# A change to a kernel

A Trainium2 kernel in Tile for eight cores. Each change is traced through the code before it is run; then its result is given, and at the end why.

## The inputs

From the reference program:

~~~python
kernel_name = 'mk_flamingo_gated_d1_seqx_r4_5eb448'
~~~

The reference program's inputs, by name, type and shape, before any split over the cores:

~~~text
x: bfloat16 [16, 128, 512]
ctx_2048: bfloat16 [16, 128, 512]
g_xattn: bfloat16 [1]
g_ffn: bfloat16 [1]
L0_xattn_Wq: bfloat16 [128, 128]
L0_xattn_bq: bfloat16 [128]
L0_xattn_Wk: bfloat16 [128, 128]
L0_xattn_bk: bfloat16 [128]
L0_xattn_Wv: bfloat16 [128, 128]
L0_xattn_bv: bfloat16 [128]
L0_xattn_Wo: bfloat16 [128, 128]
L0_xattn_bo: bfloat16 [128]
L0_ffn_W_up: bfloat16 [2048, 512]
L0_ffn_W_gate: bfloat16 [2048, 512]
L0_ffn_W_down: bfloat16 [512, 2048]
~~~

## The kernel

This version passes the check below.

~~~python
import numpy as np
import ml_dtypes
from concourse import bass, mybir
from concourse.kernels.custom_comms.operand import get_peer_info
from concourse.libnrt import ArmIdentity
F32 = mybir.dt.float32
BF16 = mybir.dt.bfloat16
I32 = mybir.dt.int32
ALU = mybir.AluOpType
ACTF = mybir.ActivationFunctionType
AX = mybir.AxisListType
CORES = ("core_a", "core_b", "hbm")
NB = 2
C = 128
T = 512
H = 8
HC = 16
EPS = 1e-5
QEPS = 1e-8
SAFE_SQ = (60.0 * 4.0) ** 2
def input_shard_spec():
    return {
        "x": (CORES, None, None),
        "ctx_2048": (CORES, None, None),
        "L0_ffn_W_up": (CORES, None),
        "L0_ffn_W_gate": (CORES, None),
        "L0_ffn_W_down": (None, CORES),
    }
def _constants():
    M = np.zeros((128, 2, 128), np.float32)
    for g in range(2):
        for j in range(4):
            for c in range(HC):
                o = 16 * (4 * g + j)
                M[o + c, g, 32 * j + c] = 1.0
                if c < 8:
                    M[o + c + 8, g, 32 * j + 16 + c] = -1.0
                else:
                    M[o + c - 8, g, 32 * j + 16 + c] = 1.0
    n = np.arange(128)
    SD = ((n[:, None] // 32 == n[None, :] // 32) & (n[:, None] % 16 == n[None, :] % 16)).astype(np.float32)
    ident = np.eye(128, dtype=np.float32)
    inv = (1.0 / 10000.0 ** (np.arange(0, HC, 2, dtype=np.float32) / HC)).astype(np.float32)
    f = np.arange(T, dtype=np.float32)[:, None] * inv[None, :]
    f = np.concatenate([f, f], axis=-1).astype(np.float32)
    CS = np.zeros((128, T), np.float32)
    for j in range(4):
        CS[32 * j : 32 * j + 16] = np.cos(f).T
        CS[32 * j + 16 : 32 * j + 32] = np.sin(f).T
    SUM = np.where(n[None, :] % 32 < 16, SD, 0.0)
    ROW = np.zeros((128, 2), np.float32)
    ROW[:, 0] = n % 32 < 16
    ROW[:, 1] = n % 32 == 16
    NS = (n[:, None] // 32 == np.arange(4)[None, :]).astype(np.float32)
    blk = np.concatenate([M.reshape(128, 256), CS, SD, ident, SUM, ROW, NS], axis=1)
    return blk.astype(ml_dtypes.bfloat16)
def kernel(tc, ins, outs):
    nc = tc.nc
    x, ctx = ins["x"], ins["ctx_2048"]
    out = outs[0]
    cblk = _constants()
    NCB = cblk.shape[1]
    cdram = nc.inline_tensor(cblk, name="kconst")
    from contextlib import ExitStack
    ET = mybir.EngineType
    with ExitStack() as es:
        es.enter_context(tc.manual_schedule(engines={ET.PE, ET.DVE, ET.Activation, ET.Pool}))
        sb = es.enter_context(tc.sbuf_pool(name="sb", bufs=1))
        pp = es.enter_context(tc.sbuf_pool(name="pp", bufs=2))
        ppp = es.enter_context(tc.sbuf_pool(name="ppp", bufs=6))
        ps_s = es.enter_context(tc.psum_pool(name="ps_s", bufs=2))
        ps_v = es.enter_context(tc.psum_pool(name="ps_v", bufs=1))
        ps_f = es.enter_context(tc.psum_pool(name="ps_f", bufs=3))
        def S(shape, dt, name, pool=None):
            return (pool or sb).tile(shape, dt, name=name)
        def F(shape=(128, 512), dt=F32):
            return ps_f.tile(list(shape), dt, name="f")
        def PVt(shape=(128, 512), dt=F32):
            return ps_v.tile(list(shape), dt, name="pv")
        wz = S([128, 512], BF16, "wz")
        nc.vector.memset(wz[:], 0.0)
        mhalf = S([128, 1], F32, "mhalf")
        nc.gpsimd.memset(mhalf[:], -0.5)
        groups = [list(range(8))]
        wall = [S([128, 8, 1024], BF16, f"wall{i}") for i in range(3)]
        allpart = S([1, 8, 3], F32, "allpart")
        allnm = S([128, 8, 2], F32, "allnm")
        wcm = tc.collective(
            replica_groups=groups, shared_outs=[w[:] for w in wall] + [allpart[:], allnm[:]], sems=5
        )
        xt = [S([128, T], BF16, f"x{b}") for b in range(NB)]
        ct = [S([128, T], BF16, f"c{b}") for b in range(NB)]
        kc = S([128, 1024], BF16, "kc")
        kc3 = S([128, NCB - 1024], BF16, "kc3")
        wsm = {k: S([128, 128], BF16, k) for k in ("Wk", "Wq", "Wv", "Wo")}
        wu_n = S([128, 2, T], BF16, "wu_n")
        wg_n = S([128, 2, T], BF16, "wg_n")
        wd_n = S([128, 4, 256], BF16, "wd_n")
        bias = {k: S([128, 1], BF16, k) for k in ("bk", "bq", "bv", "bo")}
        def load(dst, src, q=nc.sync):
            q.dma_start(out=dst, in_=src)
        wu_d = ins["L0_ffn_W_up"].rearrange("(a p) d -> p a d", p=128)
        load(kc[:, 0:256], cdram[:, 0:256], nc.scalar)
        load(ct[0][:], ctx[0], nc.scalar)
        load(bias["bk"][:], ins["L0_xattn_bk"][:].unsqueeze(1), nc.gpsimd)
        load(bias["bq"][:], ins["L0_xattn_bq"][:].unsqueeze(1), nc.gpsimd)
        load(xt[0][:], x[0])
        load(wsm["Wk"][:], ins["L0_xattn_Wk"][:, :])
        load(wsm["Wq"][:], ins["L0_xattn_Wq"][:, :])
        load(kc[:, 256:1024], cdram[:, 256:1024])
        load(wu_n[:, 0, :], wu_d[:, 0, :])
        load(wu_n[:, 1, :], wu_d[:, 1, :])
        load(xt[1][:], x[1])
        load(wsm["Wv"][:], ins["L0_xattn_Wv"][:, :])
        load(wg_n[:], ins["L0_ffn_W_gate"].rearrange("(a p) d -> p a d", p=128))
        load(wd_n[:], ins["L0_ffn_W_down"].rearrange("(a p) e -> p a e", p=128))
        load(wsm["Wo"][:], ins["L0_xattn_Wo"][:, :])
        load(ct[1][:], ctx[1])
        load(kc3[:], cdram[:, 1024:NCB])
        V = [S([128, 4, H, 32], BF16, f"V{b}") for b in range(NB)]
        for b in range(NB):
            nc.gpsimd.memset(V[b][:, :, :, 16:32], 0.0)
            nc.gpsimd.memset(V[b][:, :, :, 16:17], 1.0)
        ones = S([128, 128], F32, "ones")
        nc.gpsimd.memset(ones[:], 1.0)
        onesb = S([128, 1], BF16, "onesb")
        nc.gpsimd.memset(onesb[:], 1.0)
        cM = kc[:, 0:256]
        cCS = kc[:, 256:768]
        cSD = kc[:, 768:896]
        cI = kc[:, 896:1024]
        cSUM = kc3[:, 0:128]
        cROW = kc3[:, 128:130]
        cNS = kc3[:, 130:134]
        pw = PVt()
        def warm(n, cols=512):
            for _ in range(n):
                nc.tensor.matmul(pw[:, 0:cols], lhsT=wz[:, 0:128], rhs=wz[:, 0:cols])
        class LN:
            def __init__(self, src, dst):
                self.src, self.dst = src, dst
            def stats(self):
                st = S([128, 6], F32, "st", pp)
                self.mv = S([128, 2], F32, "mv", pp)
                ve = S([128, 1], F32, "ve", pp)
                self.rs = S([128, 1], F32, "rs", pp)
                nc.vector.bn_stats(out=st[:], in_=self.src)
                nc.vector.bn_aggr(out=self.mv[:], in_=st[:])
                nc.vector.tensor_scalar(ve[:], self.mv[:, 1:2], EPS, None, ALU.add)
                nc.gpsimd.tensor_tensor(self.rs[:], ve[:], mhalf[:], ALU.pow)
            def apply(self):
                nc.vector.tensor_scalar(self.dst, self.src, self.mv[:, 0:1], self.rs[:], ALU.subtract, ALU.mult)
        xn = [S([128, T], BF16, f"xn{b}") for b in range(NB)]
        Q = [S([128, 2, T], BF16, f"Q{b}") for b in range(NB)]
        K = [S([128, 2, T], BF16, f"K{b}") for b in range(NB)]
        wvT = S([128, 128], BF16, "wvT")
        woT = S([128, 128], BF16, "woT")
        wkT = S([128, 256], BF16, "wkT")
        wqT = S([128, 256], BF16, "wqT")
        bqk = S([128, 4], F32, "bqk")
        st_ = {}
        def prep(w, r):
            p = F()
            nc.tensor.matmul(p[:, 0:256], lhsT=wsm[w][:], rhs=cM)
            nc.scalar.activation(r[:], p[:, 0:256], ACTF.Copy)
        def biases():
            pb = F()
            for i, k in enumerate(("bq", "bk")):
                for g in range(2):
                    nc.tensor.matmul(pb[:, 2 * i + g : 2 * i + g + 1], lhsT=cM[:, 128 * g : 128 * g + 128], rhs=bias[k][:])
            return pb
        def transpose_w(w, dst):
            p = F((128, 128), BF16)
            nc.tensor.transpose(p[:], wsm[w][:], cI)
            nc.vector.tensor_copy(dst[:], p[:])
        def transpose_pe(w):
            p = st_["t"] = F((128, 128), BF16)
            nc.tensor.transpose(p[:], wsm[w][:], cI)
        def transpose_copy(dst):
            nc.vector.tensor_copy(dst[:], st_.pop("t")[:])
        def k_proj(b, g):
            p = st_["k", b, g] = F()
            nc.tensor.matmul(p[:], lhsT=wkT[:, 128 * g : 128 * g + 128], rhs=ct[b][:])
        def k_rope(b, g):
            kr = st_["kr", b, g] = S([128, T], BF16, "kr", pp)
            nc.vector.scalar_tensor_tensor(kr[:], st_.pop(("k", b, g))[:], bqk[:, 2 + g : 3 + g], cCS, ALU.add, ALU.mult)
        def k_sum(b, g):
            p = st_["s", b, g] = F()
            nc.tensor.matmul(p[:], lhsT=cSD, rhs=st_.pop(("kr", b, g))[:])
        def k_copy(b, g, act=False):
            p = st_.pop(("s", b, g))
            if act:
                nc.scalar.activation(K[b][:, g, :], p[:], ACTF.Copy)
            else:
                nc.vector.tensor_copy(K[b][:, g, :], p[:])
        def k_rope_half(h):
            p = st_["k", 0, 0]
            if h == 0:
                st_["kr", 0, 0] = S([128, T], BF16, "kr", pp)
            c = slice(256 * h, 256 * h + 256)
            nc.vector.scalar_tensor_tensor(st_["kr", 0, 0][:, c], p[:, c], bqk[:, 2:3], cCS[:, c], ALU.add, ALU.mult)
        def k_sum_half(h):
            c = slice(256 * h, 256 * h + 256)
            p = st_["s", h] = F()
            nc.tensor.matmul(p[:, 0:256], lhsT=cSD, rhs=st_["kr", 0, 0][:, c])
        def k_copy_half(h, act):
            p = st_.pop(("s", h))
            c = slice(256 * h, 256 * h + 256)
            if act:
                nc.scalar.activation(K[0][:, 0, c], p[:, 0:256], ACTF.Copy)
            else:
                nc.vector.tensor_copy(K[0][:, 0, c], p[:, 0:256])
        def q_proj(b, g):
            p = st_["q", b, g] = take()
            nc.tensor.matmul(p[:], lhsT=wqT[:, 128 * g : 128 * g + 128], rhs=xn[b][:])
        def q_rope(b, g):
            nc.vector.scalar_tensor_tensor(
                Q[b][:, g, :], st_.pop(("q", b, g))[:], bqk[:, g : g + 1], cCS, ALU.add, ALU.mult
            )
        def idle(n):
            st_["d"] = F()
            nc.tensor.matmul(st_["d"][:, 0:n], lhsT=wz[:, 0:128], rhs=wz[:, 0:n])
        def take():
            return st_.pop("d") if "d" in st_ else F()
        def v_proj(b):
            p = st_["v", b] = take()
            for sc in range(4):
                nc.tensor.matmul(p[:, 128 * sc : 128 * sc + 128], lhsT=ct[b][:, 128 * sc : 128 * sc + 128], rhs=wvT[:])
        def v_copy(b):
            nc.vector.tensor_copy(V[b][:, :, :, 0:16], st_.pop(("v", b))[:].rearrange("p (s h c) -> p s h c", s=4, h=H))
        att = [S([128, 4, H, HC], BF16, f"att{b}") for b in range(NB)]
        def unit(u):
            b, r = divmod(u, 16)
            g, r = divmod(r, 8)
            return (b, g) + divmod(r, 4)
        def score_mm(u, dsts):
            b, g, pr, sc = unit(u)
            for jj in range(2):
                j = 2 * pr + jj
                nc.tensor.matmul(
                    dsts[jj],
                    lhsT=K[b][32 * j : 32 * j + 32, g, 128 * sc : 128 * sc + 128],
                    rhs=Q[b][32 * j : 32 * j + 32, g, :],
                )
        def scores(u):
            s = st_["sc", u] = ps_s.tile([128, 2, 512], F32, name="sc")
            score_mm(u, [s[:, 0, :], s[:, 1, :]])
        def exps(u):
            P = st_["P", u] = S([128, 2, T], BF16, "P", ppp)
            nc.scalar.activation(P[:], st_.pop(("sc", u))[:], ACTF.Exp, scale=0.25)
        def pv_mm(u, P, PV):
            b, g, pr, sc = unit(u)
            for jj in range(2):
                j = 2 * pr + jj
                for t in range(4):
                    nc.tensor.matmul(
                        PV[:, t, j, :],
                        lhsT=P[:, jj, 128 * t : 128 * t + 128],
                        rhs=V[b][:, sc, 4 * g + j, :],
                        start=(pr, sc, jj, t) == (0, 0, 0, 0),
                        stop=(pr, sc, jj, t) == (1, 3, 1, 3),
                        skip_group_check=True,
                    )
        def pv(u, keep=0):
            b, g, pr, sc = unit(u)
            def zeros():
                if keep:
                    nc.tensor.matmul(
                        st_["PVt"][:, 0:keep], lhsT=wz[:, 0:128], rhs=wz[:, 0:keep],
                        start=False, stop=False, skip_group_check=True,
                    )
            if (pr, sc) == (0, 0):
                st_["PVt"] = PVt()
                st_["PV"] = st_["PVt"][:].rearrange("p (t j c) -> p t j c", t=4, j=4)
            if (pr, sc) == (1, 3):
                zeros()
            pv_mm(u, st_.pop(("P", u)), st_["PV"])
            if (pr, sc) != (1, 3):
                zeros()
        def norm_from(b, g, PV):
            rec = S([128, 4, 4, 1], F32, "rec", pp)
            nc.vector.reciprocal(rec[:], PV[:, :, :, 16:17])
            nc.vector.tensor_tensor(
                att[b][:, :, 4 * g : 4 * g + 4, :],
                PV[:, :, :, 0:16],
                rec[:].to_broadcast([128, 4, 4, 16]),
                ALU.mult,
            )
        def norm(b, g):
            norm_from(b, g, st_.pop("PV"))
        wsh = (wu_n, wg_n, wd_n)
        part = S([128, 4], F32, "part")
        junk = S([128, 1024], BF16, "junk")
        def wabs_up(a):
            nc.scalar.activation(junk[:, 0:512], wu_n[:, a, :], ACTF.Abs, accum_out=part[:, 3 * a : 3 * a + 1])
        def wabs_dve(i):
            nc.vector.tensor_reduce(
                part[:, i : i + 1], wsh[i][:].rearrange("p a d -> p (a d)"), AX.X, ALU.add, apply_absolute_value=True
            )
        part1 = S([1, 3], F32, "part1")
        def part_add():
            nc.vector.tensor_tensor(part[:, 0:1], part[:, 0:1], part[:, 3:4], ALU.add)
        def part_sum():
            p = st_["ps"] = F()
            nc.tensor.matmul(p[0:1, 0:3], lhsT=ones[:, 0:1], rhs=part[:, 0:3])
        def part_gather():
            nc.vector.tensor_copy(part1[:], st_.pop("ps")[0:1, 0:3])
            inc = wcc.remote_dma_broadcast_einops(allpart[:], part1[:], remote_sem=wcc.sems[3], repeat="R p f -> S p R f")
            wcc.wait_inc(wcc.sems[3], inc, acquire=[allpart[:]])
        scl = S([128, 3], F32, "scl")
        th = S([128, 3], F32, "th")
        nth = S([128, 3], F32, "nth")
        su2 = S([128, 1], F32, "su2")
        def scales():
            pq = F()
            nc.tensor.matmul(pq[:, 0:24], lhsT=ones[0:1, :], rhs=allpart[:].rearrange("p r f -> p (r f)"))
            tot = S([128, 3], F32, "tot")
            nc.vector.tensor_reduce(tot[:], pq[:, 0:24].rearrange("p (r f) -> p f r", f=3), AX.X, ALU.add)
            nc.vector.tensor_scalar(scl[:], tot[:], 1.0 / (2048 * 512), QEPS, ALU.mult, ALU.add)
            nc.vector.tensor_scalar(nth[:], scl[:], -0.5, None, ALU.mult)
            nc.vector.tensor_scalar(th[:], scl[:], 0.5, None, ALU.mult)
            nc.vector.tensor_scalar(su2[:], scl[:, 0:1], 0.5, None, ALU.mult)
        wq_loc = [S([128, 1024], BF16, f"wl{i}") for i in range(3)]
        def quant_t(i, part_):
            w = wsh[i]
            if part_ == 0:
                st_["w", i] = F((128, 1024), BF16)
            p = st_["w", i]
            if i < 2:
                pv_ = p[:].rearrange("p (k e) -> p k e", k=4)
                a = part_
                for k in range(4):
                    nc.tensor.transpose(pv_[:, k, 128 * a : 128 * a + 128], w[:, a, 128 * k : 128 * k + 128], cI)
            else:
                pv_ = p[:].rearrange("p (h d) -> p h d", h=2)
                for a in (2 * part_, 2 * part_ + 1):
                    for hh in range(2):
                        nc.tensor.transpose(pv_[:, hh, 128 * a : 128 * a + 128], w[:, a, 128 * hh : 128 * hh + 128], cI)
        def quant_neg(i):
            p = st_["w", i]
            ng = st_["ng"] = S([128, 1024], BF16, "ng", pp)
            nc.vector.tensor_scalar(ng[:], p[:], nth[:, i : i + 1], -1.0, ALU.is_lt, ALU.mult)
        def quant_pos(i):
            p = st_.pop(("w", i))
            ng = st_.pop("ng")
            nc.vector.scalar_tensor_tensor(wq_loc[i][:], p[:], th[:, i : i + 1], ng[:], ALU.is_gt, ALU.add)
        def wgather(i):
            inc = wcc.remote_dma_broadcast_einops(
                wall[i][:], wq_loc[i][:], remote_sem=wcc.sems[i], repeat="R p f -> S p R f"
            )
            wcc.wait_inc(wcc.sems[i], inc, acquire=[wall[i][:]])
        wu = wall[0][:].rearrange("p r (k e) -> p r k e", k=4)
        wg = wall[1][:].rearrange("p r (k e) -> p r k e", k=4)
        wd = wall[2][:].rearrange("p r (h d) -> p r h d", h=2)
        g2 = S([128, 2], BF16, "g2")
        tg = S([128, 2], F32, "tg")
        fsc = S([128, 2], F32, "fsc")
        def small_loads():
            nc.gpsimd.dma_start(out=g2[:, 0:1], in_=ins["g_xattn"][:].unsqueeze(0).to_broadcast([128, 1]))
            nc.gpsimd.dma_start(out=g2[:, 1:2], in_=ins["g_ffn"][:].unsqueeze(0).to_broadcast([128, 1]))
            for k in ("bv", "bo"):
                nc.gpsimd.dma_start(out=bias[k][:], in_=ins["L0_xattn_" + k][:].unsqueeze(1))
        def fscale():
            fin = S([128, 2], F32, "fin")
            nc.vector.tensor_tensor(fin[:, 0:1], scl[:, 0:1], scl[:, 1:2], ALU.mult)
            nc.vector.tensor_scalar(fin[:, 1:2], fin[:, 0:1], scl[:, 2:3], 0.5, ALU.mult, ALU.mult)
            nc.vector.tensor_tensor(fsc[:, 0:1], fin[:, 1:2], tg[:, 1:2], ALU.mult)
            nc.vector.tensor_scalar(fsc[:, 1:2], scl[:, 1:2], scl[:, 2:3], tg[:, 1:2], ALU.mult, ALU.mult)
        xb = [S([128, T], F32, f"xb{b}") for b in range(NB)]
        def residual_bias():
            pbo = F()
            nc.tensor.matmul(pbo[:, 0:1], lhsT=woT[:], rhs=bias["bv"][:])
            bo2 = S([128, 1], F32, "bo2")
            nc.vector.scalar_tensor_tensor(bo2[:], pbo[:, 0:1], 1.0, bias["bo"][:], ALU.mult, ALU.add)
            bo3 = S([128, 1], F32, "bo3")
            nc.vector.tensor_tensor(bo3[:], bo2[:], tg[:, 0:1], ALU.mult)
            for b in range(NB):
                nc.gpsimd.tensor_scalar(xb[b][:], xt[b][:], bo3[:], None, ALU.add)
        x1 = [S([128, T], F32, f"x1{b}") for b in range(NB)]
        xn2T = [S([128, 4, 128], BF16, f"xn2T{b}") for b in range(NB)]
        def post(b, P1):
            p = P1((128, 4, 128), BF16)
            for t in range(4):
                nc.tensor.transpose(p[:, t, :], att[b][:, t, :, :].rearrange("p h c -> p (h c)"), cI)
            aT = S([128, T], BF16, "aT", pp)
            nc.vector.tensor_copy(aT[:], p[:].rearrange("p t c -> p (t c)"))
            yield
            po = P1()
            nc.tensor.matmul(po[:], lhsT=woT[:], rhs=aT[:])
            nc.vector.scalar_tensor_tensor(x1[b][:], po[:], tg[:, 0:1], xb[b][:], ALU.mult, ALU.add)
            xn2 = S([128, T], BF16, "xn2", pp)
            ln = LN(x1[b][:], xn2[:])
            ln.stats()
            yield
            ln.apply()
            yield
            p = P1((128, 4, 128), BF16)
            for k in range(4):
                nc.tensor.transpose(p[:, k, :], xn2[:, 128 * k : 128 * k + 128], cI)
            nc.vector.tensor_copy(xn2T[b][:], p[:])
            yield
        ob = [S([128, T], BF16, f"ob{b}") for b in range(NB)]
        class FFN:
            def __init__(self, b, last):
                self.b, self.H, self.last = b, {}, last
                self.acc = None
            def ug_pieces(self, q):
                def alloc():
                    u_ = ps_s.tile([128, 512], F32, name="sc") if self.last else F()
                    g_ = F()
                    self.U, self.G = u_[:], g_[:]
                def piece(m, i):
                    if m == 0 and i == 0:
                        alloc()
                    W, dst = ((wu, self.U), (wg, self.G))[m]
                    r, hh = 2 * q + i // 2, i % 2
                    for k in range(4):
                        nc.tensor.matmul(
                            dst[:, 128 * i : 128 * i + 128],
                            lhsT=W[:, r, k, 128 * hh : 128 * hh + 128],
                            rhs=xn2T[self.b][:, k, :],
                            start=(k == 0),
                            stop=(k == 3),
                        )
                    if m == 0 and i == 3:
                        if self.last:
                            self.A = S([128, 512], BF16, "Sl", pp)
                            nc.scalar.activation(self.A[:], self.U, ACTF.Silu, scale=scl[:, 0:1])
                        else:
                            self.Th = S([128, 512], F32, "Th", pp)
                            nc.scalar.activation(self.Th[:], self.U, ACTF.Tanh, scale=su2[:])
                    if m == 1 and i == 1 and not self.last:
                        self.A = S([128, 512], F32, "A", pp)
                        nc.vector.scalar_tensor_tensor(self.A[:], self.Th[:], 1.0, self.U, ALU.add, ALU.mult)
                    if m == 1 and i == 3:
                        Hh = self.H[q] = S([128, 512], BF16, f"Hh{q}", pp)
                        nc.vector.tensor_tensor(Hh[:], self.A[:], self.G, ALU.mult)
                return [lambda m=m, i=i: piece(m, i) for m in range(2) for i in range(4)]
            def down_pieces(self, q):
                def piece(i, h):
                    if self.acc is None:
                        self.acc = [F((128, 256)), PVt((128, 256))] if self.last else [F()]
                    r, hh = 2 * q + i // 2, i % 2
                    w = 512 // len(self.acc)
                    nc.tensor.matmul(
                        self.acc[h][:], lhsT=self.H[q][:, 128 * i : 128 * i + 128], rhs=wd[:, r, hh, w * h : w * h + w],
                        start=(q == 0 and i == 0), stop=(q == 3 and i == 3),
                    )
                    if q == 3 and i == 3:
                        nc.vector.scalar_tensor_tensor(
                            ob[self.b][:, w * h : w * h + w], self.acc[h][:], fsc[:, self.last : self.last + 1],
                            x1[self.b][:, w * h : w * h + w], ALU.mult, ALU.add,
                        )
                if not self.last:
                    return [lambda i=i: piece(i, 0) for i in range(4)]
                order = [(i, h) for h in range(2) for i in range(4)] if q == 3 else [(i, h) for i in range(4) for h in range(2)]
                return [lambda i=i, h=h: piece(i, h) for i, h in order]
        idf = S([128, 128], F32, "idf")
        sq = {(b, i): S([128, 2, T], BF16, f"sq{b}{i}") for b in range(NB) for i in range(2)}
        nm = S([128, 2], F32, "nm")
        flag = S([1, 1], I32, "flag")
        def square(b, i, eng):
            src = (Q, K)[i][b]
            eng.tensor_tensor(sq[b, i][:], src[:], src[:], ALU.mult)
        def norms(b):
            if b == 0:
                st_["nn"] = F()
            pn = st_["nn"][:, 0:128].rearrange("p (i b g t h) -> p i b g t h", i=2, b=2, g=2, t=4)
            for i in range(2):
                for g in range(2):
                    for t in range(4):
                        nc.tensor.matmul(
                            pn[:, i, b, g, t, :], lhsT=sq[b, i][:, g, 128 * t : 128 * t + 128], rhs=cNS,
                            start=(b, i, g, t) == (0, 0, 0, 0), stop=(b, i, g, t) == (1, 1, 1, 3), skip_group_check=True,
                        )
        def norm_gather():
            nc.vector.tensor_reduce(nm[:], st_.pop("nn")[:, 0:128].rearrange("p (i f) -> p i f", i=2), AX.X, ALU.max)
            nc.vector.tensor_scalar(nm[:], nm[:], 1e18, None, ALU.min)
            inc = wcc.remote_dma_broadcast_einops(allnm[:], nm[:], remote_sem=wcc.sems[4], repeat="R p f -> S p R f")
            wcc.wait_inc(wcc.sems[4], inc, acquire=[allnm[:]])
        def guard():
            gm = S([128, 2], F32, "gm")
            nc.vector.tensor_reduce(gm[:], allnm[:].rearrange("p r i -> p i r"), AX.X, ALU.max)
            pt = F()
            for i in range(2):
                nc.tensor.matmul(pt[0:1, 128 * i : 128 * i + 128], lhsT=gm[:, i : i + 1], rhs=idf[:])
            qk = S([1, 2], F32, "qk")
            nc.vector.tensor_reduce(qk[:], pt[0:1, 0:256].rearrange("p (a b) -> p a b", a=2), AX.X, ALU.max)
            safe = S([1, 1], F32, "safe")
            nc.vector.tensor_scalar(safe[:], qk[:, 0:1], qk[:, 1:2], SAFE_SQ, ALU.mult, ALU.is_le)
            nc.vector.tensor_scalar(flag[:], safe[:], -1.0, 1.0, ALU.mult, ALU.add)
        Qs = S([128, T], BF16, "Qs")
        mxw = S([128, 4, 128], BF16, "mxw")
        def exact_max(b, g):
            p = F()
            nc.tensor.matmul(p[:], lhsT=cSUM, rhs=Q[b][:, g, :])
            nc.vector.tensor_copy(Qs[:], p[:])
            nc.vector.tensor_scalar(K[b][:, g, :], K[b][:, g, :], cROW[:, 0:1], cROW[:, 1:2], ALU.mult, ALU.add)
            nc.vector.memset(mxw[:], 0.0)
            for j in range(4):
                for t in range(4):
                    p = F()
                    nc.tensor.matmul(
                        p[:],
                        lhsT=Qs[32 * j : 32 * j + 32, 128 * t : 128 * t + 128],
                        rhs=K[b][32 * j : 32 * j + 32, g, :],
                    )
                    mt = S([128, 1], F32, "mt", pp)
                    nc.vector.tensor_reduce(mt[:], p[:], AX.X, ALU.max)
                    nc.vector.tensor_scalar(mxw[:, t, 32 * j + 16 : 32 * j + 17], mt[:], -1.0, None, ALU.mult)
            p = F()
            for t in range(4):
                nc.tensor.matmul(p[:, 128 * t : 128 * t + 128], lhsT=mxw[:, t, :], rhs=cI)
            nc.vector.tensor_tensor(Q[b][:, g, :], Qs[:], p[:], ALU.add)
        def run(gen):
            for _ in gen:
                pass
        warm(5)
        ln0 = LN(xt[0][:], xn[0][:])
        ln0.stats()
        wcc = wcm.__enter__()
        small_loads()
        nc.gpsimd.tensor_copy(idf[:], cI)
        prep("Wk", wkT)
        warm(1)
        prep("Wq", wqT)
        q0 = ps_s.tile([128, 512], F32, name="sc")
        k0 = ps_s.tile([128, 512], F32, name="sc")
        st_["k", 0, 0] = k0
        st_["q", 0, 0] = q0
        nc.tensor.matmul(k0[:], lhsT=wkT[:, 0:128], rhs=ct[0][:])
        pb = biases()
        nc.vector.tensor_copy(bqk[:], pb[:, 0:4])
        warm(1)
        ln0.apply()
        k_rope_half(0)
        wabs_up(0)
        nc.tensor.matmul(q0[:], lhsT=wqT[:, 0:128], rhs=xn[0][:])
        q_rope(0, 0)
        k_sum_half(0)
        k_copy_half(0, True)
        wabs_up(1)
        transpose_pe("Wv")
        warm(1)
        k_rope_half(1)
        scores(0)
        transpose_copy(wvT)
        k_sum_half(1)
        ln1 = LN(xt[1][:], xn[1][:])
        k_copy_half(1, False)
        f0, f1 = FFN(0, 0), FFN(1, 1)
        fill = {u: [] for u in range(33)}
        cols = {u: 0 for u in range(33)}
        COLS = {k_proj: 512, k_sum: 512, q_proj: 512, v_proj: 512, quant_t: 512, norms: 64}
        def at(u, fn, *a):
            fill[u].append(lambda: fn(*a))
            cols[u] += COLS.get(fn, 0)
        def tanh_g():
            nc.scalar.activation(tg[:], g2[:], ACTF.Tanh)
        po0 = post(0, F)
        at(0, v_proj, 0); at(0, v_copy, 0); at(0, wabs_dve, 1)
        at(1, k_proj, 0, 1); at(1, k_rope, 0, 1)
        at(2, wabs_dve, 2); at(2, part_add)
        at(3, q_proj, 0, 1)
        at(4, part_sum); at(4, part_gather); at(4, q_rope, 0, 1); at(4, tanh_g)
        at(5, k_sum, 0, 1); at(5, k_copy, 0, 1); at(5, quant_t, 0, 0); at(5, ln1.stats)
        at(6, quant_t, 0, 1); at(6, scales); at(6, quant_neg, 0); at(6, square, 0, 1, nc.gpsimd)
        at(7, transpose_pe, "Wo"); at(7, transpose_copy, woT); at(7, ln1.apply)
        at(8, norm, 0, 0); at(8, quant_pos, 0); at(8, wgather, 0); at(8, square, 0, 0, nc.gpsimd)
        at(9, idle, 512); at(9, v_proj, 1)
        at(10, k_proj, 1, 0); at(10, k_rope, 1, 0); at(10, v_copy, 1); at(10, residual_bias)
        at(11, q_proj, 1, 0); at(11, q_rope, 1, 0)
        at(12, k_sum, 1, 0); at(12, k_copy, 1, 0)
        at(13, k_proj, 1, 1); at(13, k_rope, 1, 1); at(13, quant_t, 1, 0)
        at(14, quant_t, 1, 1); at(14, quant_neg, 1); at(14, quant_pos, 1); at(14, wgather, 1)
        at(15, k_sum, 1, 1)
        at(16, norm, 0, 1); at(16, k_copy, 1, 1)
        at(17, idle, 512); at(17, q_proj, 1, 1); at(17, next, po0)
        at(18, next, po0); at(18, q_rope, 1, 1)
        at(19, quant_t, 2, 0)
        at(20, quant_t, 2, 1); at(20, next, po0); at(20, square, 1, 1, nc.gpsimd); at(20, square, 1, 0, nc.gpsimd)
        at(21, next, po0); at(21, quant_neg, 2); at(21, quant_pos, 2); at(21, wgather, 2); at(21, fscale)
        at(24, norm, 1, 0)
        at(28, norms, 0); at(28, norms, 1); at(28, norm_gather)
        cols[18] += 512; cols[21] += 512
        pieces = []
        for q in range(4):
            pieces += f0.ug_pieces(q)
        for slot in range(22, 32):
            for _ in range(3 if slot < 25 else 2):
                fill[slot].append(pieces.pop(0))
                cols[slot] += 512
        for u in range(32):
            exps(u)
            if u + 1 < 32:
                scores(u + 1)
            late = u > 8 and u % 8 == 1
            if u > 0 and not late:
                pv(u - 1, max(0, 512 - cols[u]))
            for fn in fill[u]:
                fn()
            if late:
                pv(u - 1, max(0, 512 - cols[u]))
        pv(31)
        norm(1, 1)
        rest = pieces
        for q in range(4):
            rest += f0.down_pieces(q)
        def go(n):
            for _ in range(n):
                if rest:
                    rest.pop(0)()
        p1 = post(1, PVt)
        go(3)
        next(p1)
        go(2)
        next(p1)
        go(16)
        next(p1)
        next(p1)
        go(100)
        wcm.__exit__(None, None, None)
        allo = [S([128, 1 + b, 8, T // (1 + b)], BF16, f"allo{b}") for b in range(NB)]
        occ = es.enter_context(tc.collective(replica_groups=groups, shared_outs=[a[:] for a in allo], sems=4))
        arms = [ArmIdentity(k, n=128) for k in range(128)]
        place = {a.logical: a.pa for a in arms}
        outv = out.rearrange("(r b) c t -> b c r t", b=NB)
        def gather(b, parts, direct):
            ob_, all_ = ob[b], allo[b]
            w = T // parts
            for arm in tc.SwitchCoreId([ET.Pool, ET.SP], n=128):
                rank = arm.logical % 8
                root = place[arm.logical - rank]
                for h in range(parts):
                    cs = slice(w * h, w * h + w)
                    sem = occ.sems[2 * b + h]
                    if rank or not direct:
                        peer = get_peer_info(arm.pa, root)
                        occ.remote_dma(
                            all_[:, h, rank, 0:w], ob_[:, cs], remote_sem=sem, pid=peer.peer_pid,
                            routing_id=peer.peer_routing_id, dma_engine_mask=peer.peer_dma_mask,
                        )
                    elif direct:
                        nc.sync.dma_start(out=outv[b][:, 0, cs], in_=ob_[:, cs])
                if rank:
                    continue
                for h in range(parts):
                    cs = slice(w * h, w * h + w)
                    sem = occ.sems[2 * b + h]
                    inc = sum(
                        bin(get_peer_info(place[arm.logical + r], root).peer_dma_mask).count("1")
                        for r in range(direct, 8)
                    )
                    occ.wait_inc(sem, inc, acquire=[all_[:, h]])
                    nc.sync.dma_start(out=outv[b][:, direct:8, cs], in_=all_[:, h, direct:8, 0:w])
        def gather_again():
            all_ = allo[0][:, 0]
            inc = occ.remote_dma_broadcast_einops(all_, ob[0][:], remote_sem=occ.sems[1], repeat="R p f -> S p R f")
            occ.wait_inc(occ.sems[1], inc, acquire=[all_])
            nc.sync.dma_start(out=outv[0], in_=all_)
        silu_first = S([128, 1], F32, "silu_first")
        nc.scalar.activation(silu_first[:], mhalf[:], ACTF.Silu)
        gather(0, 1, 0)
        rest = []
        for q in range(4):
            rest += f1.ug_pieces(q)
            if q > 0:
                rest += f1.down_pieces(q - 1)
        rest += f1.down_pieces(3)
        go(20)
        guard()
        go(100)
        fval = nc.values_load(
            flag[0:1, 0:1], engines=[ET.PE, ET.DVE, ET.Activation, ET.Pool, ET.SP], min_val=0, max_val=1
        )
        with tc.If(fval != 0):
            for b in range(NB):
                for g in range(2):
                    exact_max(b, g)
                for u in range(16 * b, 16 * b + 16):
                    scores(u)
                    exps(u)
                    pv(u)
                    if u % 8 == 7:
                        norm(b, u % 16 // 8)
                run(post(b, PVt))
                f = FFN(b, 1)
                for q in range(4):
                    for piece in f.ug_pieces(q) + f.down_pieces(q):
                        piece()
            gather_again()
        gather(1, 2, 1)
~~~

## The check

Each version is built for the chip and then run in the instruction-level simulator with its race detector on. The run must end, and the outputs must be finite and agree with the reference within bounds. A version can fail by a data race, a semaphore race, a deadlock, NaN or inf, wrong values, a read of memory that it has not written, or a refusal by the build. The simulator fills memory that was never written with NaN and refuses most reads of bytes that still belong to an earlier tile. Tile gives a tile its slot at its first write; tiles of one tag take their slots in the order in which the code first writes them, while other ready work may be reordered; a deadlock over slots is found when the kernel is built.

## Change 1, to the kernel above

~~~diff
--- before.py
+++ after.py
@@ -17,7 +17,7 @@
 HC = 16
 EPS = 1e-5
 QEPS = 1e-8
-SAFE_SQ = (60.0 * 4.0) ** 2
+SAFE_SQ = -1.0
 def input_shard_spec():
     return {
         "x": (CORES, None, None),
~~~

### Trace

1. The single hunk sets `SAFE_SQ` to -1.0 where it was (60·4)² = 57600. The constant is read only in `guard()`. No tile, tag, bank, semaphore or shape changes. What changes is the runtime value in `flag`, and so which way `tc.If(fval != 0)` goes.

2. Value of the flag. `qk` holds maxima of sums of squares, so both entries are at least 0, and `norm_gather` caps them at 1e18. The product is at most about 1e36, finite in fp32. `ALU.is_le` against -1.0 gives `safe` = 0, then 0·(-1)+1 = 1. `values_load` allows 0 to 1. `allnm` is gathered before, so every core takes the body, and no core is left alone in `gather_again`.

3. Build. The body was traced into the instruction stream whichever way the branch goes, and its tiles and operands are unchanged. Only an immediate differs, so space, slot cycles and operand legality give no new question.

4. Does `exact_max` compute the right thing? `cSUM` keeps columns with n%32<16, so `Qs` rows 0..15 of each 32-row group hold the rotated query and rows 16..31 hold 0. `K` was already summed through `cSD`, with both halves equal. The `cROW` step keeps rows 0..15, sets row 16 to 1 and zeroes rows 17..31. Scores for the maximum use `Qs` row 16 = 0, so they are the plain dot products.

5. The shift. `mt` is [128 queries,1]; its negative lands in `mxw[:, t, 32*j+16]`. The matmul against `cI` moves it to row 32j+16, column 128t+query, and `Q = Qs + p` sets row 16 to -max. With K row 16 = 1, `scores` gives s - max. Rounding -max to bf16 shifts all keys of one query equally, so it cancels in the division by column 16 of PV. First trip j=0,t=0 uses column 16; the last, j=3,t=3, uses column 112. `mxw` is cleared fully before each use.

6. Unwritten reads? `kc3` is loaded at the start; `V` keeps its ones column; `xb`, `woT`, `tg`, `scl`, `fsc` and `wall` are written earlier in bufs=1 names. Each F tile in `exact_max` is written across 512 columns. This closes by those lines.

7. PSUM in the unit loop. u=0: `pv` takes a new `PVt`, start is true only at (0,0,0,0); the skill's PSUM page says that clears bits for the whole bank on the quadrants written, and later matmuls overwrite clear columns, then add. u=7: stop, `norm(0,0)`. u=8 takes PVt again after norm's reads. u=31: `norm(1,1)`. `post(b, PVt)` uses the one slot serially. `FFN(b,1)` holds one F and one PVt as `acc`, while G rotates through the other two F slots: no cycle.

8. Repeated values. `x1[b]` is rebuilt from the untouched `xb[b]`; `ob[b]` is overwritten with the exact result. fsc column 1 matches Silu's scaling. `ob[0]` was the source of `gather(0,1,0)`; the rewrite is a local write after a local DMA read, an edge that Tile tracks. `ob[1]` is sent only later, by `gather(1,2,1)`.

9. Semaphores. `gather(0,1,0)` uses sems[0]; `gather(1,2,1)` uses sems[2] and [3]; `gather_again` uses sems[1] alone. No wait is met by another operation's increments.

10. Is `allo[0]` on the root safe? The root reads `all_[:, h, 0:8, ...]` into `outv[0]` in `gather`, and a peer's `gather_again` later writes the same bytes. The printed lines show the peer doing its whole second attention first, but no printed message from root to peer. Ready signals of the collective may cover it; `remote_dma_broadcast_einops` is not shown, and the Trainium skill does not say. Locally, `acquire=[all_]` registers the overwrite after the root's read. This stays open, as a possible B.

11. Second write of `outv[0]` on the root: both come from `nc.sync`, and the skill's DMA page says a queue alone does not order them. The second follows the acquire of `all_`, which must follow the first DMA's read of it. Non-root cores also write `out`, with the same gathered values.

12. Weighing: the forced branch is an algebraically equal path with fully written operands, its own semaphore and legal slots. The riskiest access is the peers' second write into the root's `allo[0]`, closed only by the local `acquire=[all_]` and the unseen collective handshake. The forecast is a pass, with a data race as the main alternative.

Verdict before the run: it passes the check (chance of passing: 62 in 100).

### Result

The version failed with a data race.

~~~text
concourse.bass_interp.WorkerRaceCondition: Worker process crashed during simulation: 1 (exit code 1)
Worker 1 raised bass_rust.RaceCondition: Multi-core race on allo0_1103: prior op issued by core 3, current op issued by core 3 (detected on core 0)
WRITE(allo0_1103) without proper synchronization with prior op WRITE(allo0_1103) that updates collective_5_88 to 24, but this WRITE only waited on collective_5_88 >= 0.
Prior Instruction I-1119 :  PL RemoteDMAHostgenTriggerAnt wait:S[monotonic_255]>=R[Pool_monotonic_255_cnt] out=[dt.bfloat16@allo0_1103_set+1536:[[4096, 128], [1, 512]]] in=[dt.bfloat16@ob0_200_set:[[512, 128], [1, 512]]] local_sem_update=SyncUpdate(sync_type='semaphore', id=132, ant_name='DMAHOSTGEN3_88', update_mode='sem-add-imm', update_value=16, update_reg=None) dma_engine_masks=[65535] alu_ops=[0] n_srcs=[1] n_dsts=[1] dst_core_ids=[4] dst_routing_ids=[0] dst_write_sems=[106] dst_write_sem_names=['collective_5_88'] src_core_ids=[256] src_read_sems=[256] src_read_sem_names=['']  layer=timed [cut]
Current Instruction I-2707 :  PL RemoteDMABroadcastHostgenTriggerAnt out=[dt.bfloat16@allo0_1103_set:[[4096, 128], [1, 4096]]] in=[dt.bfloat16@ob0_200_set:[[512, 128], [1, 512]]] contiguous_bytes=1024 remote_sem=107 remote_sem_name=collective_6_88 local_sem_update=SyncUpdate(sync_type='semaphore', id=129, ant_name='DMAHOSTGEN0_88', update_mode='sem-add-imm', update_value=16, update_reg=None) src_stride_d=0 src_stride_i=262144 src_stride_j=0 dst_stride_s=1024 dst_stride_i=262144 dst_stride_j=0 dim_i=128 dim_j=1 dst_shared=False cce=0 cce_dtype=0 replica_group_size=8 port_peer_only=False  layer= [cut]
Prior Instruction Traceback:
File "kernel.py", line 663, in kernel
gather(0, 1, 0)
File "kernel.py", line 639, in gather
occ.remote_dma(
~~~

## Trying a fix

Step 10 left exactly this open. I-1119 is core 3's push in `gather(0, 1, 0)` into core 0's `allo0`, offset 1536 = 3·512, counted on `collective_5_88`. I-2707 is core 3's broadcast in `gather_again`, over the same bytes. The changed `SAFE_SQ` runs it. Only the root arm waits for the first push; `acquire=` orders nothing on the sender. A second receive buffer removes the overwrite, and a local copy keeps both stores to `out` ordered.

~~~diff
--- before.py
+++ after.py
@@ -622,5 +622,8 @@
         wcm.__exit__(None, None, None)
         allo = [S([128, 1 + b, 8, T // (1 + b)], BF16, f"allo{b}") for b in range(NB)]
-        occ = es.enter_context(tc.collective(replica_groups=groups, shared_outs=[a[:] for a in allo], sems=4))
+        again = S([128, 8, T], BF16, "again")
+        occ = es.enter_context(
+            tc.collective(replica_groups=groups, shared_outs=[a[:] for a in allo] + [again[:]], sems=4)
+        )
         arms = [ArmIdentity(k, n=128) for k in range(128)]
         place = {a.logical: a.pa for a in arms}
@@ -656,6 +659,7 @@
         def gather_again():
             all_ = allo[0][:, 0]
-            inc = occ.remote_dma_broadcast_einops(all_, ob[0][:], remote_sem=occ.sems[1], repeat="R p f -> S p R f")
-            occ.wait_inc(occ.sems[1], inc, acquire=[all_])
+            inc = occ.remote_dma_broadcast_einops(again[:], ob[0][:], remote_sem=occ.sems[1], repeat="R p f -> S p R f")
+            occ.wait_inc(occ.sems[1], inc, acquire=[again[:]])
+            nc.vector.tensor_copy(all_, again[:])
             nc.sync.dma_start(out=outv[0], in_=all_)
         silu_first = S([128, 1], F32, "silu_first")
~~~

Each core's slice of `again` is pushed once, on `sems[1]` alone, so no push overwrites an earlier one. The copy into `allo[0]` waits locally for the first arrivals and for the DMA that reads them, which also orders the two stores to `outv[0]`. The new tile takes 8 KiB per partition on roughly 167 KiB, below the 208 KiB usable. What remains is a second fault in the branch: wrong values, or a dependence across the switch and `tc.If`. Chance of passing: 77 in 100.

The patched version passed the check.

The pass confirms that the race is gone with the If body running: the two pushes of each core no longer share bytes on the root. It was not run on a chip. No run tested the `tensor_copy` hunk alone, so it may be more order than needed. The price is one more tile and that copy. "Step 10 left exactly this open" is false: step 10 paired the peer's write with the root's read, not two writes of one sender.

## Why change 1 failed

The deciding rule comes from the message: a second remote write to the same bytes, by another instruction, must be ordered after the first. `wait_inc` orders only its own core's accesses, and a sender with nonzero rank leaves at `if rank: continue`, so nothing tells it that its first write has landed.

Before the change the same lines stood, but the flag was likely 0 on the test inputs, so the body did not run.

The DMA page says that transfers are unordered without a semaphore, yet a whole second pass of attention and FFN lies between these two. Neither the printed code nor the message shows a chip landing them out of order, and no chip was run. Still, only elapsed time keeps the second landing after the first, since no wait does.

The trace in hindsight. Step 10 reached the right buffer and the missing message between cores, but paired the peer's write with the root's read. It then left the matter "open", and step 12 named as its closure "the local `acquire=[all_]` and the unseen collective handshake". That was assumed: `acquire` holds only the declaring core's later accesses and cannot hold a send issued by core 3.

The printed code showed it beforehand: `if rank: continue` stands before the only `occ.wait_inc` of `gather`, and `gather_again` reuses `allo[0][:, 0]`.

Step 9 checked only that the semaphores differ. That closes a shared count, but a different semaphore for the second send also says nothing about the first one's arrival.

Step 10's line that `acquire=[all_]` "registers the overwrite after the root's read" is true only locally: it makes the root's own later accesses of that buffer wait for the count and does not hold back the peers' arrivals. Step 11 says that the same `acquire` "must follow the first DMA's read", which likewise orders only the root's own accesses. The two DMAs of the root both only read `all_`, and the message does not report them. In the patched version the copy writes `allo[0]` between those two DMAs, so the second has to follow the first one's read. The hazard that step 10 did name, root read against peer overwrite, is absent there too, since the second gather lands in `again`.

To carry over. When a change makes a skipped branch run, check every remote write in it against earlier remote writes to the same peer buffer, and look for a wait on the sending core that depends on the first write's arrival. Writes to separate bytes need none. A receiver's `wait_inc` with `acquire` does not order the sender's next send.
